# Final output phase: the last row block is computed in two column halves in separate PSUM banks, with its own LayerNorm tail

A Trainium2 kernel in raw Bass, reviewed for correctness before it was run.

## The reference

~~~python
import numpy as np
import jax
import jax.numpy as jnp
def _softmax(x, axis=-1):
    return jax.nn.softmax(x, axis=axis)
def _gelu(x):
    return jax.nn.gelu(x, approximate=True)
def _silu(x):
    return jax.nn.silu(x)
def _sigmoid(x):
    return jax.nn.sigmoid(x)
def _layernorm(x, axis=-1, eps=1e-05):
    m = jnp.mean(x, axis=axis, keepdims=True)
    v = jnp.var(x, axis=axis, keepdims=True)
    return (x - m) / jnp.sqrt(v + eps)
def _scatter_add(tgt, idx, src, axis=0):
    return tgt.at[idx].add(src)
def _segment_sum(src, seg, n):
    return jax.ops.segment_sum(src, seg, n)
kernel_name = 'mk_adj_resnorm_d2_adj_r2_7b6e1e'
def setup_inputs(seed: int=0):
    np.random.seed(seed)
    _w = jnp.asarray
    def _rec_inputs():
        import jax
        import jax.numpy as jnp
        _gk = jax.random.key(seed)
        x = 0.5 + 0.2887 * jax.random.normal(jax.random.fold_in(_gk, 1), (2048, 512), jnp.float32)
        _a = jax.random.bernoulli(jax.random.fold_in(_gk, 2), 0.00390625, (2048, 2048))
        _a = jnp.logical_or(_a, jnp.swapaxes(_a, -1, -2))
        _a = jnp.logical_or(_a, jnp.eye(2048, dtype=bool))
        _af = _a.astype(jnp.float32)
        _af = _af * jax.random.uniform(jax.random.fold_in(_gk, 3), (2048, 2048), jnp.float32, 0.05, 1)
        adj = _af
        return (x, adj)
    x, adj = _rec_inputs()
    def _L0_gnn_setup():
        import jax, jax.numpy as jnp
        import numpy as np
        NBITS = 4
        N_NODES = 4096
        IN_F = 512
        OUT_F = 512
        def _act_quant(x, alpha, b):
            n = float(2 ** b - 1)
            xd = x / alpha
            xc = jnp.minimum(xd, 1.0)
            xq = jnp.round(xc * n) / n
            return xq * alpha
        def _weight_quant(w, alpha, b):
            n = float(2 ** b - 1)
            wd = w / alpha
            wc = jnp.clip(wd, -1.0, 1.0)
            wq = jnp.round(jnp.abs(wc) * n) / n * jnp.sign(wc)
            return wq * alpha
        key = jax.random.key(seed)
        k1, k2, k3 = jax.random.split(key, 3)
        stdv = 1.0 / np.sqrt(OUT_F)
        inp = {'input': jax.random.uniform(k1, (N_NODES, IN_F), dtype=jnp.float32), 'adj': jax.random.uniform(k2, (N_NODES, N_NODES), dtype=jnp.float32), 'adj_scaling_factor': jnp.float32(2.0), 'weight': jax.random.uniform(k3, (IN_F, OUT_F), minval=-stdv, maxval=stdv, dtype=jnp.float32), 'wgt_alpha': jnp.float32(3.0), 'act_alpha': jnp.float32(1.0), 'act_alpha2': jnp.float32(1.0)}
        return inp
    _L0_gnn_all = _L0_gnn_setup()
    _L0_gnn_in = {k: v for k, v in _L0_gnn_all.items() if k in ('adj_scaling_factor', 'weight', 'wgt_alpha', 'act_alpha', 'act_alpha2')}
    del _L0_gnn_all
    def _L1_gnn_setup():
        import jax, jax.numpy as jnp
        import numpy as np
        N = 4096
        D = 512
        def adjacent_mat(adj):
            adj = adj + jnp.eye(adj.shape[0], dtype=adj.dtype)
            deg = jnp.sum(adj, axis=1)
            dinv = jnp.where(deg > 0, deg ** (-0.5), 0.0).astype(adj.dtype)
            return dinv[:, None] * adj * dinv[None, :]
        key = jax.random.key(seed)
        k1, k2 = jax.random.split(key)
        x = jax.random.normal(k1, (N, D), dtype=jnp.float32)
        Coefficient2 = 1e-08 * jnp.ones((N, N), dtype=jnp.float32)
        A = jax.random.uniform(k2, (N, N), dtype=jnp.float32)
        return {'x': x, 'Coefficient2': Coefficient2, 'A': A}
    _L1_gnn_all = _L1_gnn_setup()
    _L1_gnn_in = {k: v for k, v in _L1_gnn_all.items() if k in ()}
    del _L1_gnn_all
    return {'x': x, 'adj': adj, 'L0_gnn_adj_scaling_factor': _L0_gnn_in['adj_scaling_factor'], 'L0_gnn_weight': _L0_gnn_in['weight'], 'L0_gnn_wgt_alpha': _L0_gnn_in['wgt_alpha'], 'L0_gnn_act_alpha': _L0_gnn_in['act_alpha'], 'L0_gnn_act_alpha2': _L0_gnn_in['act_alpha2']}
def reference(x, adj, L0_gnn_adj_scaling_factor, L0_gnn_weight, L0_gnn_wgt_alpha, L0_gnn_act_alpha, L0_gnn_act_alpha2):
    import jax
    import jax.numpy as jnp
    def _L0_gnn_ref(input, adj, adj_scaling_factor, weight, wgt_alpha, act_alpha, act_alpha2):
        import jax, jax.numpy as jnp
        import numpy as np
        NBITS = 4
        N_NODES = 4096
        IN_F = 512
        OUT_F = 512
        def _act_quant(x, alpha, b):
            n = float(2 ** b - 1)
            xd = x / alpha
            xc = jnp.minimum(xd, 1.0)
            xq = jnp.round(xc * n) / n
            return xq * alpha
        def _weight_quant(w, alpha, b):
            n = float(2 ** b - 1)
            wd = w / alpha
            wc = jnp.clip(wd, -1.0, 1.0)
            wq = jnp.round(jnp.abs(wc) * n) / n * jnp.sign(wc)
            return wq * alpha
        bit = NBITS
        wb = bit - 1
        mean = jax.lax.stop_gradient(jnp.mean(weight))
        std = jax.lax.stop_gradient(jnp.std(weight, ddof=1))
        w_norm = (weight - mean) / std
        weight_q = _weight_quant(w_norm, wgt_alpha, wb)
        x = _act_quant(input, act_alpha, bit)
        wgt_delta = wgt_alpha / (2 ** (bit - 1) - 1)
        act_delta = act_alpha / (2 ** bit - 1)
        support = jnp.matmul(x / act_delta, weight_q / wgt_delta)
        support = support * act_delta * wgt_delta
        support = jax.nn.relu(support)
        support_q = _act_quant(support, act_alpha2, bit)
        support_delta = act_alpha2 / (2 ** bit - 1)
        output = jnp.matmul(adj / adj_scaling_factor, support_q / support_delta)
        return output * adj_scaling_factor * support_delta
    def _L1_gnn_ref(x, Coefficient2, A):
        import jax, jax.numpy as jnp
        import numpy as np
        N = 4096
        D = 512
        def adjacent_mat(adj):
            adj = adj + jnp.eye(adj.shape[0], dtype=adj.dtype)
            deg = jnp.sum(adj, axis=1)
            dinv = jnp.where(deg > 0, deg ** (-0.5), 0.0).astype(adj.dtype)
            return dinv[:, None] * adj * dinv[None, :]
        A_c = jax.lax.stop_gradient(A)
        adj = adjacent_mat((A_c + A_c.T) * 0.5)
        y = Coefficient2 @ adj
        y = y @ x
        return y
    x = _layernorm(x + _L0_gnn_ref(x, adj, L0_gnn_adj_scaling_factor, L0_gnn_weight, L0_gnn_wgt_alpha, L0_gnn_act_alpha, L0_gnn_act_alpha2), axis=-1)
    x = _layernorm(x + _L1_gnn_ref(x, adj, adj), axis=-1)
    return x
_drawn_inputs = setup_inputs
def setup_inputs(seed=0):
    import zlib
    import numpy as np
    out = dict(_drawn_inputs(seed))
    spreads = {}
    factors = {}
    for name, (base, spread) in spreads.items():
        noise = np.random.default_rng([zlib.crc32(name.encode()), seed]).standard_normal(out[name].shape)
        drawn = base * np.exp(spread * noise) if base else spread * noise
        out[name] = jnp.asarray(drawn.astype(out[name].dtype))
    for name, factor in factors.items():
        out[name] = (out[name] * factor).astype(out[name].dtype)
    return out
~~~

## The kernel before

This version passed the check below.

Parts that the change does not touch are left out, as marked.

~~~python
from contextlib import ExitStack
import concourse.bass as bass
from concourse import mybir
F32 = mybir.dt.float32
F32R = mybir.dt.float32r
F16 = mybir.dt.float16
U8 = mybir.dt.uint8
I32 = mybir.dt.int32
ALU = mybir.AluOpType
ACT = mybir.ActivationFunctionType
AX = mybir.AxisListType
RMAX = bass.bass_isa.ReduceOp.max
RADD = bass.bass_isa.ReduceOp.add
P = 128
MAGIC = 1.5 * 2.0 ** 23
EXPONENT = 0x7F800000
TOP = 2.0 ** 14
ZS = 2.0 ** 11
US = 2.0 ** 5
EPS = 1e-5
BITS_A = 15.0
BITS_W = 7.0
SF, ALPHA_W, ALPHA_A, ALPHA_A2 = range(4)
def build(nc, x, adj, sf, weight, wgt_alpha, act_alpha, act_alpha2, out):
    N, F = x.shape
    NB = N // P
    FC = F // P
    J = 4
    NS = NB // J
    LOADS = [(0, 2), (2, 2), (4, 4), (8, 4), (12, 4)]
    H = NB // 2
    NZP = NB - J
    AT0 = 4
    LEAD = 4
# ... lines 35 to 38 left out
    WARM = 45
    WN = F * F
# ... lines 41 to 46 left out
    x1_d = nc.dram_tensor("x1_scratch", (NB, P, F), F32, kind="Internal").ap()
    u_d = nc.dram_tensor("u_scratch", (H, P, 2, F), F16, kind="Internal").ap()
    with ExitStack() as ctx:
        def sb(name, shape, dt):
            return ctx.enter_context(nc.sbuf_tensor(name, shape, dt))
        def sem(name):
            return ctx.enter_context(nc.semaphore(name))
# ... lines 54 to 73 left out
        rmax = sb("rmax", [P, 2 * J], F32)
        rmx = sb("rmx", [P, 3], F32)
        cst = sb("cst", [P, 2], F32)
        pow2 = sb("pow2", [P, NS], F32)
        s_a = sb("s_a", [P, NS], F32)
        inv_a = sb("inv_a", [P, NS], F32)
        c2 = sb("c2", [P, NS], F32)
        c4 = sb("c4", [P, NS], F32)
        rowsum = sb("rowsum", [P, NB], F32)
        colsum = sb("colsum", [P, NB, NS], F32)
        deg = sb("deg", [P, NB], F32)
        degm = sb("degm", [P, NB], F32)
        dpow = sb("dpow", [P, NB], F32)
        dinv = sb("dinv", [P, NB], F32)
        dz = sb("dz", [P, NB], F32)
        eu = sb("eu", [P, NB], F32)
        nhalf = sb("nhalf", [P, NB], F32)
        bsc = sb("bsc", [P, 4], F32)
        bst = sb("bst", [P, 6], F32)
        mv = sb("mv", [P, 2, 2], F32)
        rv = sb("rv", [P, 2, 3], F32)
        with nc.sbuf_tensor("wi", [P, FC, F], F32R) as wi, nc.sbuf_tensor("xit", [P, 2, 2, F], F32R) as xit:
            pass
        sa = sb("sa", [P, 2, H, P], F32)
        bb = sb("bb", [P, 2, 2, H, P], F16)
        xz = bb[:, :, :, :, :].rearrange("p a t k c -> p (a t k c)").bitcast(F32).rearrange(
            "p (s f) -> p s f", s=4)
        xr = at_hi[:, :, N // 2:N].bitcast(F32)
        t1 = at_lo[:, 2:4, N // 2:N].bitcast(F32)
        wr = at_lo[:, 6:6 + FC, N // 2:N].bitcast(F32)
        ps = ctx.enter_context(nc.psum_tensor("ps", [P, 8, 512], F32))
        OUT, XT, TB = 0, 2, 4
        par_zero = sem("par_zero")
        ident_zero = sem("ident_zero")
        ident_done = sem("ident_done")
        consts = sem("consts")
        ld_par = sem("ld_par")
        ld_w = [sem(f"ld_w{c}") for c in range(FC)]
        ld_x = [sem(f"ld_x{g}") for g in range(len(LOADS))]
        ld_nat = [sem(f"ld_nat{j}") for j in range(J)]
        ld_xe = [sem(f"ld_xe{i}") for i in range(2)]
        ld_xz = [sem(f"ld_xz{i}") for i in range(4)]
        ld_sa = [sem(f"ld_sa{i}") for i in range(2)]
# ... lines 117 to 147 left out
        rs_done = sem("rs_done")
        bs_done = sem("bs_done")
        mv_done = sem("mv_done")
        ve_done = sem("ve_done")
        rstd_done = sem("rstd_done")
        nmr_done = sem("nmr_done")
        ln_out = sem("ln_out")
        dg_step = sem("dg_step")
        dg_pow = sem("dg_pow")
        dg_done = sem("dg_done")
        zph = sem("zph")
        zp_done = sem("zp_done")
        zdh = sem("zdh")
        zd_done = sem("zd_done")
        add1 = sem("add1")
        add2 = sem("add2")
        diag = sem("diag")
        bh_done = sem("bh_done")
        b_done = sem("b_done")
        half_used = sem("half_used")
        uh_done = sem("uh_done")
        def bank(n):
            return ps[:, n % 2, :] if isinstance(n, int) else ps[:, bass.ds(n % 2, 1), :].rearrange("p a f -> p (a f)")
        N2, N3, N4 = NB, 2 * NB, 3 * NB
        block = ctx.enter_context(nc.Block())
        @block.sync
        def _(sp):
            for c in range(FC):
                sp.dma_start(wr[:, c, :], w_v[:, c, :]).then_inc(ld_w[c], 16)
            sp.wait_ge(par_zero, 1)
            for i, a in enumerate((sf, wgt_alpha, act_alpha, act_alpha2)):
                sp.dma_start(par[0:1, i:i + 1], a.rearrange("(a b) -> a b", a=1)).then_inc(ld_par, 16)
            for g, (b, n) in enumerate(LOADS):
                sp.dma_start(xr[:, b:b + n, :], x_rows[:, b:b + n, :]).then_inc(ld_x[g], 16)
            for j in range(J):
                sp.dma_start(nat[:, j, :], adj_rows[j]).then_inc(ld_nat[j], 16)
            for i in range(2):
                sp.dma_start(xe[:, i, :], x_blk[i]).then_inc(ld_xe[i], 16)
            def store_x1(m, i):
                sp.wait_ge(ln_out, LN0 + m + 1)
                sp.dma_start(x1_d[m], x1t[:, i, :]).then_inc(st_x1[i], 16)
            def load_x(m, i):
                sp.wait_ge(out_free, N2 + m - 1)
                sp.dma_start(xe[:, i, :], x_blk[m]).then_inc(ld_xe[i], 16)
            def superblock(S):
                sp.wait_ge(at_done, AT0 + S * NB + NB)
# ... lines 194 to 206 left out
            for i in range(2):
                sp.wait_ge(st_x1[i], ST0 + 16 * (NZP // 2))
            for k in range(4):
                sp.dma_start(xz[:, k, :], x1_d[k]).then_inc(ld_xz[k], 16)
# ... lines 211 to 221 left out
            def load_half(i, h):
                sp.wait_ge(b_done, 2 * i + h - 1)
                sp.dma_start(sa[:, h, :, :], adj_half[h, :, :, bass.ts(i, P)]).then_inc(ld_sa[h], 16)
            load_half(1, 0)
            store_x1(NZP + 2, 0)
# ... lines 227 to 232 left out
            load_half(H, 1)
            with sp.Fori(H + 1, NB) as i:
                load_half(i, 0)
                load_half(i, 1)
            for i in range(2):
                sp.wait_ge(st_x1[i], ST0 + 16 * (NB // 2))
                sp.dma_start(xe[:, i, :], x1_d[i]).then_inc(ld_xe[i], 16)
            sp.wait_ge(out_ready, N4)
            sp.wait_ge(st_u, 16 * (H - 1))
            for k in range(H - 1):
                sp.dma_start(z[:, H + k, :, :], u_d[k]).then_inc(ld_u[k], 16)
            sp.wait_ge(st_u, 16 * H)
            sp.dma_start(z[:, NB - 1, :, :], u_d[H - 1]).then_inc(ld_u[H - 1], 16)
            def final(m, b, i, more):
                sp.wait_ge(ln_out, LN0 + m + 1)
                sp.dma_start(out_blk[b], x1t[:, i, :]).then_inc(st_x1[i], 16)
                if more:
                    sp.wait_ge(out_free, N4 + b + 1)
                    sp.dma_start(xe[:, i, :], x1_d[b + 2]).then_inc(ld_xe[i], 16)
            with sp.Fori(0, NB // 2 - 1) as g:
                for i in range(2):
                    final(NB + 2 * g + i, 2 * g + i, i, True)
            for i in range(2):
                final(2 * NB - 2 + i, NB - 2 + i, i, False)
            for i in range(2):
                sp.wait_ge(st_x1[i], ST0 + 16 * NB)
        @block.gpsimd
        def _(pool):
            nc.gpsimd.memset(par[:, :], 0.0).then_inc(par_zero, 1)
            nc.gpsimd.memset(ident[:, :], 0.0).then_inc(ident_zero, 1)
            nc.gpsimd.memset(cst[:, 0:1], EPS).then_inc(consts, 1)
            nc.gpsimd.memset(cst[:, 1:2], 0.0).then_inc(consts, 1)
            nc.gpsimd.memset(nhalf[:, :], -0.5).then_inc(consts, 1)
            nc.gpsimd.memset(mv[:, :, :], 0.0).then_inc(ln_out, LN0)
            nc.gpsimd.memset(colsum[:, :, :], 0.0).then_inc(at_done, AT0)
            nc.gpsimd.memset(rowsum[:, :], 0.0).then_inc(rs_done, RS0)
            for i in range(2):
                nc.gpsimd.memset(rv[:, i, :], 0.0).then_inc(st_x1[i], ST0)
            pool.wait_ge(ident_zero, 1)
            nc.gpsimd.affine_select(out=ident[:, :], in_=ident[:, :], compare_op=ALU.not_equal, fill=1.0,
                                    base=0, pattern=[[-1, P]], channel_multiplier=1).then_inc(ident_done, 1)
            pool.wait_ge(ld_par, 64)
            nc.gpsimd.partition_all_reduce(parb[:, :], par[:, :], P, RADD).then_inc(par_all, 1)
            pool.wait_ge(w_mom, 1)
            nc.gpsimd.partition_all_reduce(wst[:, 3:4], wst[:, 0:1], P, RADD).then_inc(w_tot, 1)
            pool.wait_ge(w_step, 3)
            nc.gpsimd.partition_all_reduce(wst[:, 4:5], wst[:, 2:3], P, RADD).then_inc(w_tot, 1)
            pool.wait_ge(w_step, 4)
            pool.wait_ge(consts, 3)
            nc.gpsimd.tensor_tensor(wst[:, 6:7], wst[:, 5:6], nhalf[:, 0:1], ALU.pow).then_inc(w_tot, 1)
            def levels(b):
                pool.wait_ge(x_clip, b + 1)
                nc.gpsimd.tensor_scalar(xr[:, b, :], xr[:, b, :], BITS_A, MAGIC, ALU.mult, ALU.add).then_inc(x_int, 1)
            for b in range(H):
                levels(b)
            def largest(S):
                pool.wait_ge(rmx_part, S + 1)
                nc.gpsimd.tensor_tensor(rmx[:, 2:3], rmx[:, 0:1], cst[:, 1:2], ALU.add).then_inc(rmx_copy, 1)
                pool.wait_ge(consts, 3)
                pool.wait_ge(rmx_copy, S + 1)
                nc.gpsimd.partition_all_reduce(rmx[:, 1:2], rmx[:, 2:3], P, RMAX).then_inc(rmx_all, 1)
            for b in range(NB):
                pool.wait_ge(clip_done, b + 1)
                nc.gpsimd.tensor_scalar(q_sb[:, b, :], t1[:, b % 2, :], 1.0, -MAGIC, ALU.mult, ALU.add).then_inc(q_done, 1)
                if b == NB - 3:
                    largest(0)
                if b + H < NB:
                    levels(b + H)
            def rstd(m, i):
                pool.wait_ge(mv_done, m + 1)
                nc.gpsimd.tensor_tensor(rv[:, i, 0:1], mv[:, i, 1:2], cst[:, 0:1], ALU.add).then_inc(ve_done, 1)
                pool.wait_ge(ve_done, m + 1)
                nc.gpsimd.tensor_tensor(rv[:, i, 1:2], rv[:, i, 0:1], nhalf[:, 0:1], ALU.pow).then_inc(rstd_done, 1)
                pool.wait_ge(consts, 3)
                pool.wait_ge(rstd_done, m + 1)
                nc.gpsimd.tensor_scalar(rv[:, i, 2:3], mv[:, i, 0:1], rv[:, i, 1:2], -1.0,
                                        ALU.mult, ALU.mult).then_inc(nmr_done, 1)
            with pool.Fori(0, NS - 1) as S:
                for j in range(J - 1):
                    rstd(S * J + j, j % 2)
                largest(S + 1)
                rstd(S * J + J - 1, (J - 1) % 2)
            pool.wait_ge(dg_step, NS + 6)
            nc.gpsimd.tensor_tensor(dpow[:, :], degm[:, :], nhalf[:, :], ALU.pow).then_inc(dg_pow, 1)
            for j in range(J):
                rstd(NZP + j, j % 2)
            with pool.Fori(H, NB) as i:
                pool.wait_ge(out_free, N3 + i + 1)
                pool.dma_start(u_d[i - H], u_st).then_inc(st_u, 16)
            with pool.Fori(0, NB // 2) as g:
                for i in range(2):
                    rstd(NB + 2 * g + i, i)
        @block.scalar
        def _(act):
            def x_hi(b, i):
                act.wait_ge(xt_done, b + 1)
                if not isinstance(b, int) or b >= 2:
                    act.wait_ge(out_ready, b - 1)
                nc.scalar.activation(xit[:, i, 0, :], ps[:, XT + i, :], ACT.Copy, bias=-MAGIC).then_inc(xh_done, 1)
            def relu(b, i):
                act.wait_ge(out_ready, b + 1)
                if not isinstance(b, int) or b >= 2:
                    act.wait_ge(q_done, b - 1)
                else:
                    act.wait_ge(par_step, 4)
                nc.scalar.activation(t1[:, i, :], ps[:, OUT + i, :], ACT.Relu, scale=c1[:, 0:1]).then_inc(out_free, 1)
            def weight_int(c):
                act.wait_ge(w_level, c + 1)
                nc.scalar.activation(wi[:, c, :], wr[:, c, :], ACT.Copy, bias=-MAGIC).then_inc(wi_done, 1)
            act.wait_ge(w_step, 1)
            for c in range(FC):
# ... lines 344 to 365 left out
            def sum_rows(S, j):
                act.wait_ge(ld_nat[j], 16 * S + 16)
                act.wait_ge(rs_done, RS0 + S * J + j)
                nc.scalar.activation(dump[:, :], nat[:, j, :], ACT.Copy,
                                     accum_out=rowsum[:, bass.ds(S * J + j, 1)]).then_inc(rs_done, 1)
            def normalise(m, i, used):
                act.wait_ge(nmr_done, m + 1)
                act.wait_ge(st_x1[i], used)
                nc.scalar.activation(x1t[:, i, :], ts[:, i, :], ACT.Identity, scale=rv[:, i, 1:2],
                                     bias=rv[:, i, 2:3]).then_inc(ln_out, 1)
            def split_adj(S, first):
                act.wait_ge(sc_done, S + 1)
                for k in range(NB):
                    at_high(S, k)
                    if k == 3 * NB // 4 - 1 and not first:
                        normalise(S * J - 1, (J - 1) % 2, ST0 + 32 * S - 16)
            def superblock(S, first):
                split_adj(S, first)
                if first:
# ... lines 385 to 402 left out
            def z_here(j):
                k = NZP + j
                act.wait_ge(ln_out, LN0 + k + 1)
                nc.scalar.activation(z[:, k, 0, :], x1t[:, j % 2, :], ACT.Copy, scale=dz[:, k:k + 1]).then_inc(zdh, 1)
            def last_norm(j):
                if j >= 2:
# ... lines 409 to 427 left out
            act.wait_ge(dg_done, 1)
            act.wait_ge(at_done, AT0 + NS * NB)
            for k in range(0, 4):
                z_back(k)
# ... lines 432 to 439 left out
            act.wait_ge(zp_done, NZP - 2)
            b_high(0, 0, True)
            act.wait_ge(zp_done, NZP)
            b_high(0, 1, False)
            last_norm(2)
            z_here(2)
            last_norm(3)
            z_here(3)
            with act.Fori(1, H) as i:
                b_high(i, 0, True)
                u_high(i - 1, q_u[:, bass.ds(i - 1, 1), 0, :].rearrange("p a f -> p (a f)"))
                b_high(i, 1, False)
            b_high(H, 0, False)
            u_high(H - 1, q_u[:, H - 1, 0, :])
            b_high(H, 1, True)
            act.wait_ge(zd_done, J)
            act.wait_ge(st_x1[0], ST0 + 16 * (NB // 2))
            b_high(H + 1, 0, False)
            u_high(H, u_st[:, 0, :])
            b_high(H + 1, 1, True)
            with act.Fori(H + 2, NB) as i:
                b_high(i, 0, False)
                u_staged(i - 1)
                b_high(i, 1, True)
            u_staged(NB - 1)
            act.wait_ge(st_u, 16 * H)
            with act.Fori(0, NB // 2) as g:
                for i in range(2):
                    normalise(NB + 2 * g + i, i, ST0 + 16 * (NB // 2) + 16 * g)
        @block.vector
        def _(dve):
            def step(s, n, ins):
                ins.then_inc(s, 1)
                dve.wait_ge(s, n)
            for c in range(FC):
                dve.wait_ge(ld_w[c], 16)
                nc.vector.bn_stats(wbn[:, c, :], wr[:, c, :]).then_inc(w_stat, 1)
            dve.wait_ge(w_stat, FC)
            nc.vector.bn_aggr(wst[:, 0:2], wbn[:, :, :].rearrange("p c s -> p (c s)")).then_inc(w_mom, 1)
            dve.wait_ge(par_all, 1)
            step(par_step, 1, nc.vector.reciprocal(pinv[:, :], parb[:, :]))
            dve.wait_ge(w_tot, 1)
            step(w_step, 1, nc.vector.tensor_scalar(wst[:, 3:4], wst[:, 3:4], -1.0 / P, None, ALU.mult))
            step(w_step, 2, nc.vector.tensor_scalar(wst[:, 2:3], wst[:, 0:1], wst[:, 3:4], None, ALU.add))
            nc.vector.scalar_tensor_tensor(out=wst[:, 2:3], in0=wst[:, 2:3], scalar=wst[:, 2:3],
                                           in1=wst[:, 1:2], op0=ALU.mult, op1=ALU.add).then_inc(w_step, 1)
            def clip_x(b, blocks):
                for g, (first, _) in enumerate(LOADS):
                    if first == b:
                        dve.wait_ge(ld_x[g], 16)
                v = xr[:, b:b + blocks, :]
                nc.vector.tensor_scalar(v, v, pinv[:, ALPHA_A:ALPHA_A + 1], 1.0, ALU.mult,
                                        ALU.min).then_inc(x_clip, blocks)
            clip_x(0, 1)
            dve.wait_ge(w_tot, 2)
# ... lines 495 to 504 left out
            def x_lo(b, i):
                dve.wait_ge(xh_done, b + 1)
                nc.vector.scalar_tensor_tensor(out=xit[:, i, 1, :], in0=ps[:, XT + i, :], scalar=-MAGIC,
                                               in1=xit[:, i, 0, :].bitcast(F32), op0=ALU.add,
                                               op1=ALU.subtract).then_inc(xl_done, 1)
            dve.wait_ge(w_tot, 3)
            step(w_step, 5, nc.vector.tensor_scalar(wst[:, 7:8], wst[:, 6:7], pinv[:, ALPHA_W:ALPHA_W + 1], BITS_W,
# ... lines 512 to 516 left out
            def level_w(c):
                dve.wait_ge(w_top, c + 1)
                nc.vector.tensor_scalar(wr[:, c, :], wr[:, c, :], -BITS_W, MAGIC, ALU.max, ALU.add).then_inc(w_level, 1)
            scale_w(0)
            scale_w(1)
# ... lines 522 to 531 left out
            def row_max(S, j):
                dve.wait_ge(ld_nat[j], 16 * S + 16)
                nc.vector.tensor_reduce(rmax[:, 2 * j:2 * j + 2],
                                        nat[:, j, :].rearrange("p (h n) -> p h n", h=2), AX.X, ALU.max,
                                        apply_absolute_value=True).then_inc(rmax_done, 1)
            def scales(S):
                def col(t):
# ... lines 539 to 547 left out
                nc.vector.tensor_scalar(col(c2), col(inv_a), k2[:, 0:1], None, ALU.mult)
                nc.vector.tensor_scalar(col(c4), col(inv_a), 1.0 / US, None, ALU.mult).then_inc(sc_done, 1)
            def clip(b, i):
                dve.wait_ge(out_free, b + 1)
                nc.vector.tensor_scalar(t1[:, i, :], t1[:, i, :], BITS_A, MAGIC, ALU.min, ALU.add).then_inc(clip_done, 1)
            clip_x(4, 2)
            def pair(g, rows):
# ... lines 555 to 567 left out
            clip_x(10, 2)
            pair(2, False)
            clip_x(12, 2)
            clip_x(14, 2)
            for g in range(G0, G0 + J):
                dve.wait_ge(ld_nat[g - G0], 16)
                pair(g, True)
            with dve.Fori(G0 + J, NB // 2) as g:
                pair(g, False)
            scales(0)
            clip(NB - 2, 0)
            clip(NB - 1, 1)
            def at_low(S, k):
                dve.wait_ge(ah_done, S * NB + k + 1)
                nc.vector.scalar_tensor_tensor(out=at_lo[:, k, bass.ts(S, J * P)], in0=ps[:, TB + k % 4, :],
                                               scalar=s_a[:, bass.ds(S, 1)], in1=at_hi[:, k, bass.ts(S, J * P)],
                                               op0=ALU.mult, op1=ALU.subtract).then_inc(at_done, 1)
            def residual(m, n, i, scale):
                dve.wait_ge(out_ready, n + 1)
                dve.wait_ge(ld_xe[i], 16 * (m // 2) + 16)
                dve.wait_ge(ln_out, LN0 + m - 1)
                nc.vector.scalar_tensor_tensor(out=ts[:, i, :], in0=ps[:, OUT + i, :], scalar=scale,
                                               in1=xe[:, i, :], op0=ALU.mult, op1=ALU.add).then_inc(out_free, 1)
            def statistics(m, n, i):
                dve.wait_ge(out_free, n + 1)
                nc.vector.bn_stats(bst[:, :], ts[:, i, :]).then_inc(bs_done, 1)
            def mean_var(m, i):
                dve.wait_ge(consts, 3)
                dve.wait_ge(bs_done, m + 1)
                nc.vector.bn_aggr(mv[:, i, :], bst[:, :]).then_inc(mv_done, 1)
            def moments(m, n, i, scale):
                residual(m, n, i, scale)
                statistics(m, n, i)
                mean_var(m, i)
            def add_high(i, h):
                dve.wait_ge(ld_sa[h], 16 * i + 16)
                nc.vector.scalar_tensor_tensor(out=sa[:, h, :, :], in0=at_hi[:, H * h:H * h + H, bass.ts(i, P)],
                                               scalar=inv_a[:, bass.ds(i // J, 1)], in1=sa[:, h, :, :],
                                               op0=ALU.mult, op1=ALU.add).then_inc(add1, 1)
            def add_low(i, h, diagonal):
                n = 2 * i + h
                dve.wait_ge(add1, n + 1)
                nc.vector.scalar_tensor_tensor(out=sa[:, h, :, :], in0=at_lo[:, H * h:H * h + H, bass.ts(i, P)],
                                               scalar=inv_a[:, bass.ds(i // J, 1)], in1=sa[:, h, :, :],
                                               op0=ALU.mult, op1=ALU.add).then_inc(add2, 1)
                if diagonal:
                    dve.wait_ge(add2, n + 1)
                    d = sa[:, h, bass.ds(i - H * h, 1), :].rearrange("p a c -> p (a c)")
                    nc.vector.scalar_tensor_tensor(out=d, in0=ident[:, :], scalar=2.0, in1=d, op0=ALU.mult,
                                                   op1=ALU.add).then_inc(diag, 1)
            def split_block(S, k, first):
                at_low(S, k)
                m, n, i = S * J - 1, N2 + S * J - 1, (J - 1) % 2
                if k == 3 and not first:
                    residual(m, n, i, c2[:, bass.ds(S - 1, 1)])
                if k == 6 and not first:
                    statistics(m, n, i)
                if k == 7 and not first:
                    mean_var(m, i)
            def superblock(S, first):
                for k in range(NB):
                    split_block(S, k, first)
# ... lines 630 to 643 left out
            def degree_term(S, others):
                if S > 0:
                    dve.wait_ge(dg_step, 4 + S)
                nc.vector.scalar_tensor_tensor(out=deg[:, :], in0=colsum[:, :, S], scalar=inv_a[:, S:S + 1],
                                               in1=others, op0=ALU.mult, op1=ALU.add).then_inc(dg_step, 1)
            for k in range(NB):
                split_block(NS - 1, k, False)
                if k == 9:
                    nc.vector.tensor_reduce(bsc[:, 0:1], pow2[:, :], AX.X, ALU.max).then_inc(dg_step, 1)
                elif k == 10:
                    dve.wait_ge(dg_step, 1)
                    nc.vector.tensor_scalar(bsc[:, 0:1], bsc[:, 0:1], 4.0, 2.0, ALU.mult, ALU.add).then_inc(dg_step, 1)
                elif k == 11:
                    dve.wait_ge(dg_step, 2)
# ... lines 658 to 669 left out
            degree_term(NS - 1, deg[:, :])
            dve.wait_ge(dg_step, NS + 4)
            step(dg_step, NS + 5, nc.vector.tensor_scalar(deg[:, :], deg[:, :], 0.5, 1.0, ALU.mult, ALU.add))
            nc.vector.tensor_scalar(degm[:, :], deg[:, :], 1e-30, None, ALU.max).then_inc(dg_step, 1)
            def z_back(k):
                dve.wait_ge(zph, k + 1)
                nc.vector.scalar_tensor_tensor(out=z[:, k, 1, :], in0=xz[:, k % 4, :], scalar=dz[:, k:k + 1],
                                               in1=z[:, k, 0, :], op0=ALU.mult, op1=ALU.subtract).then_inc(zp_done, 1)
            def z_here(j):
                k = NZP + j
                dve.wait_ge(zdh, j + 1)
                nc.vector.scalar_tensor_tensor(out=z[:, k, 1, :], in0=x1t[:, j % 2, :], scalar=dz[:, k:k + 1],
                                               in1=z[:, k, 0, :], op0=ALU.mult, op1=ALU.subtract).then_inc(zd_done, 1)
            def add_half(i, h, diagonal):
                add_high(i, h)
                add_low(i, h, diagonal)
            def b_low(i, h):
                dve.wait_ge(bh_done, 2 * i + h + 1)
                nc.vector.scalar_tensor_tensor(out=bb[:, h, 1, :, :], in0=sa[:, h, :, :], scalar=bsc[:, 2:3],
                                               in1=bb[:, h, 0, :, :], op0=ALU.mult,
                                               op1=ALU.subtract).then_inc(b_done, 1)
            def u_low(i, hi, lo):
                dve.wait_ge(uh_done, i + 1)
                nc.vector.scalar_tensor_tensor(out=lo, in0=bank(i), scalar=eu[:, bass.ds(i, 1)], in1=hi,
                                               op0=ALU.mult, op1=ALU.subtract).then_inc(out_free, 1)
            def last_residual(j):
                residual(NZP + j, N2 + NZP + j, j % 2, c2[:, NS - 1:NS])
# ... lines 697 to 724 left out
            z_here(2)
            add_low(1, 0, True)
            z_here(3)
            def rest_of_strip(i, first, hi, lo):
                add_high(i, 1)
                b_low(i, 0)
                add_low(i, 1, not first)
                u_low(i - 1, hi, lo)
                b_low(i, 1)
            def strip(i, first, hi, lo):
                add_half(i, 0, first)
                rest_of_strip(i, first, hi, lo)
            def u_block(i, t):
                return q_u[:, bass.ds(i, 1), t, :].rearrange("p a f -> p (a f)")
            rest_of_strip(1, True, q_u[:, 0, 0, :], q_u[:, 0, 1, :])
            with dve.Fori(2, H) as i:
                strip(i, True, u_block(i - 1, 0), u_block(i - 1, 1))
            strip(H, False, q_u[:, H - 1, 0, :], q_u[:, H - 1, 1, :])
            with dve.Fori(H + 1, NB) as i:
                strip(i, False, u_st[:, 0, :], u_st[:, 1, :])
            u_low(NB - 1, u_st[:, 0, :], u_st[:, 1, :])
            with dve.Fori(0, NS) as S:
                for j in range(J):
                    moments(NB + S * J + j, N4 + S * J + j, j % 2, c4[:, bass.ds(S, 1)])
        @block.tensor
        def _(pe):
            pe.wait_ge(ident_done, 1)
            def keep_warm(n):
                for _ in range(n):
                    nc.tensor.transpose(ps[:, TB, 0:P], ident[:, :], ident[:, :])
            keep_warm(WARM)
            def turn_x(b):
                pe.wait_ge(x_int, b + 1)
                if b >= 2:
                    pe.wait_ge(xl_done, b - 1)
                for c in range(FC):
                    mm = nc.tensor.transpose(ps[:, XT + b % 2, c * P:(c + 1) * P], xr[:, b, c * P:(c + 1) * P],
                                             ident[:, :])
                mm.then_inc(xt_done, 1)
            def times_w(b):
                pe.wait_ge(xl_done, b + 1)
                if b >= 2:
                    pe.wait_ge(out_free, b - 1)
                for c in range(FC):
                    if b == 0:
                        pe.wait_ge(wi_done, c + 1)
                    if c == FC // 2 and 0 < b < NB - 2:
                        turn_x(b + 2)
                    for t in range(2):
                        mm = nc.tensor.matmul(ps[:, OUT + b % 2, :], xit[:, b % 2, t, c * P:(c + 1) * P],
                                              wi[:, c, :], start=(c + t == 0), stop=(c == FC - 1 and t == 1))
                mm.then_inc(out_ready, 1)
            def turn_adj(S, k):
                pe.wait_ge(at_done, S * NB + k + 1)
                for j in range(J):
                    if k == 0:
                        pe.wait_ge(ld_nat[j], 16 * S + 16)
                    mm = nc.tensor.transpose(ps[:, TB + k % 4, j * P:(j + 1) * P], nat[:, j, k * P:(k + 1) * P],
                                             ident[:, :])
                mm.then_inc(tb_ready, 1)
            turn_x(0)
            keep_warm(WARM // 10)
# ... lines 787 to 794 left out
            def superblock(S, last):
                for j in range(J):
                    pe.wait_ge(out_free, N2 + S * J + j - 1)
                    for k in range(NB):
                        if j == 0:
                            if k + LEAD < NB:
                                turn_adj(S, k + LEAD)
                            pe.wait_ge(at_done, AT0 + S * NB + k + 1)
                            pe.wait_ge(q_done, k + 1)
                        if j == J - 1 and k == NB - 4 and not last:
                            for kk in range(LEAD):
                                turn_adj(S + 1, kk)
                        for a in (at_hi, at_lo):
                            mm = nc.tensor.matmul(ps[:, OUT + j % 2, :], a[:, k, bass.ts(S * J + j, P)],
                                                  q_sb[:, k, :], start=(k == 0 and a is at_hi),
                                                  stop=(k == NB - 1 and a is at_lo))
                    mm.then_inc(out_ready, 1)
            with pe.Fori(0, NS - 1) as S:
                superblock(S, False)
            superblock(NS - 1, True)
            def times_z(i, parity, first):
                pe.wait_ge(out_free, N3 + i - 1)
                for h in range(2):
                    pe.wait_ge(b_done, 2 * i + h + 1)
                    for kk in range(H):
                        k = h * H + kk
                        if first and k >= NZP:
                            pe.wait_ge(zd_done, k - NZP + 1)
                        for a, t in ((0, 0), (0, 1), (1, 0)):
                            mm = nc.tensor.matmul(ps[:, OUT + parity, :], bb[:, h, a, kk, :], z[:, k, t, :],
                                                  start=(k == 0 and a + t == 0), stop=(k == NB - 1 and a == 1))
                    mm.then_inc(half_used if h == 0 else out_ready, 1)
            times_z(0, 0, True)
            times_z(1, 1, False)
            with pe.Fori(1, NB // 2) as g:
                times_z(2 * g, 0, False)
                times_z(2 * g + 1, 1, False)
            def times_u(g, first):
                for i in range(2):
                    pe.wait_ge(out_free, N4 + 2 * g + i - 1)
                    for k in range(NB):
                        if first and i == 0:
                            if k < H:
                                pe.wait_ge(out_free, N3 + k + 1)
                            else:
                                pe.wait_ge(ld_u[k - H], 16)
                        u = q_u[:, k, :, :] if k < H else z[:, k, :, :]
                        for a, t in ((at_hi, 0), (at_hi, 1), (at_lo, 0)):
                            mm = nc.tensor.matmul(ps[:, OUT + i, :], a[:, k, bass.ts(2 * g + i, P)], u[:, t, :],
                                                  start=(k == 0 and a is at_hi and t == 0),
                                                  stop=(k == NB - 1 and a is at_lo))
                    mm.then_inc(out_ready, 1)
            times_u(0, True)
            with pe.Fori(1, NB // 2) as g:
                times_u(g, False)
_INS = ["x", "adj", "L0_gnn_adj_scaling_factor", "L0_gnn_weight", "L0_gnn_wgt_alpha", "L0_gnn_act_alpha",
        "L0_gnn_act_alpha2"]
def kernel(**inputs):
    import numpy as _np
    import concourse.bacc as _bacc
    from concourse import mybir as _mybir
    from concourse.bass_utils import run_bass_kernel_spmd as _run
    nc = _bacc.Bacc("TRN2", target_bir_lowering=False, num_devices=1)
    arrays, args = {}, []
    for name in _INS:
        a = _np.ascontiguousarray(inputs[name])
        arrays[f"in_{name}_dram"] = a
        args.append(nc.dram_tensor(f"in_{name}_dram", a.shape, _mybir.dt.from_np(a.dtype), kind="ExternalInput").ap())
    args.append(nc.dram_tensor("out_0_dram", inputs["x"].shape, _mybir.dt.float32, kind="ExternalOutput").ap())
    build(nc, *args)
    r = _run(nc, [arrays], core_ids=[0])
    return r.results[0]["out_0_dram"]
~~~

## The change

The change shortens the serial tail after the last matmul. The last 128-row block is computed as two 256-column halves in two PSUM banks that are idle by then, so the Vector engine can do the residual add and statistics of the first half while the Tensor engine computes the second. The two sets of statistics are merged by one `bn_aggr`. The last normalisation runs on the Vector engine as subtract-then-multiply, which drops the negative-mean-times-rstd step on GpSimd and the hop to the Scalar engine.

~~~diff
--- before.py
+++ after.py
@@ -88,9 +88,9 @@
         dz = sb("dz", [P, NB], F32)
         eu = sb("eu", [P, NB], F32)
         nhalf = sb("nhalf", [P, NB], F32)
         bsc = sb("bsc", [P, 4], F32)
-        bst = sb("bst", [P, 6], F32)
+        bst = sb("bst", [P, 12], F32)
         mv = sb("mv", [P, 2, 2], F32)
         rv = sb("rv", [P, 2, 3], F32)
         with nc.sbuf_tensor("wi", [P, FC, F], F32R) as wi, nc.sbuf_tensor("xit", [P, 2, 2, F], F32R) as xit:
             pass
@@ -165,8 +165,12 @@
         bh_done = sem("bh_done")
         b_done = sem("b_done")
         half_used = sem("half_used")
         uh_done = sem("uh_done")
+        half_ready = sem("half_ready")
+        half_sum = sem("half_sum")
+        last_rstd = sem("last_rstd")
+        last_out = sem("last_out")
         def bank(n):
             return ps[:, n % 2, :] if isinstance(n, int) else ps[:, bass.ds(n % 2, 1), :].rearrange("p a f -> p (a f)")
         N2, N3, N4 = NB, 2 * NB, 3 * NB
         block = ctx.enter_context(nc.Block())
@@ -251,10 +255,11 @@
                     sp.dma_start(xe[:, i, :], x1_d[b + 2]).then_inc(ld_xe[i], 16)
             with sp.Fori(0, NB // 2 - 1) as g:
                 for i in range(2):
                     final(NB + 2 * g + i, 2 * g + i, i, True)
-            for i in range(2):
-                final(2 * NB - 2 + i, NB - 2 + i, i, False)
+            final(2 * NB - 2, NB - 2, 0, False)
+            sp.wait_ge(last_out, 1)
+            sp.dma_start(out_blk[NB - 1], x1t[:, 1, :]).then_inc(st_x1[1], 16)
             for i in range(2):
                 sp.wait_ge(st_x1[i], ST0 + 16 * NB)
         @block.gpsimd
         def _(pool):
@@ -318,11 +323,16 @@
                 rstd(NZP + j, j % 2)
             with pool.Fori(H, NB) as i:
                 pool.wait_ge(out_free, N3 + i + 1)
                 pool.dma_start(u_d[i - H], u_st).then_inc(st_u, 16)
-            with pool.Fori(0, NB // 2) as g:
+            with pool.Fori(0, NB // 2 - 1) as g:
                 for i in range(2):
                     rstd(NB + 2 * g + i, i)
+            rstd(2 * NB - 2, 0)
+            pool.wait_ge(mv_done, 2 * NB)
+            nc.gpsimd.tensor_tensor(rv[:, 1, 0:1], mv[:, 1, 1:2], cst[:, 0:1], ALU.add).then_inc(ve_done, 1)
+            pool.wait_ge(ve_done, 2 * NB)
+            nc.gpsimd.tensor_tensor(rv[:, 1, 1:2], rv[:, 1, 0:1], nhalf[:, 0:1], ALU.pow).then_inc(last_rstd, 1)
         @block.scalar
         def _(act):
             def x_hi(b, i):
                 act.wait_ge(xt_done, b + 1)
@@ -462,11 +472,12 @@
                 u_staged(i - 1)
                 b_high(i, 1, True)
             u_staged(NB - 1)
             act.wait_ge(st_u, 16 * H)
-            with act.Fori(0, NB // 2) as g:
+            with act.Fori(0, NB // 2 - 1) as g:
                 for i in range(2):
                     normalise(NB + 2 * g + i, i, ST0 + 16 * (NB // 2) + 16 * g)
+            normalise(2 * NB - 2, 0, ST0 + 16 * (NB - 1))
         @block.vector
         def _(dve):
             def step(s, n, ins):
                 ins.then_inc(s, 1)
@@ -589,13 +600,13 @@
                 nc.vector.scalar_tensor_tensor(out=ts[:, i, :], in0=ps[:, OUT + i, :], scalar=scale,
                                                in1=xe[:, i, :], op0=ALU.mult, op1=ALU.add).then_inc(out_free, 1)
             def statistics(m, n, i):
                 dve.wait_ge(out_free, n + 1)
-                nc.vector.bn_stats(bst[:, :], ts[:, i, :]).then_inc(bs_done, 1)
+                nc.vector.bn_stats(bst[:, 0:6], ts[:, i, :]).then_inc(bs_done, 1)
             def mean_var(m, i):
                 dve.wait_ge(consts, 3)
                 dve.wait_ge(bs_done, m + 1)
-                nc.vector.bn_aggr(mv[:, i, :], bst[:, :]).then_inc(mv_done, 1)
+                nc.vector.bn_aggr(mv[:, i, :], bst[:, 0:6]).then_inc(mv_done, 1)
             def moments(m, n, i, scale):
                 residual(m, n, i, scale)
                 statistics(m, n, i)
                 mean_var(m, i)
@@ -742,11 +753,28 @@
             strip(H, False, q_u[:, H - 1, 0, :], q_u[:, H - 1, 1, :])
             with dve.Fori(H + 1, NB) as i:
                 strip(i, False, u_st[:, 0, :], u_st[:, 1, :])
             u_low(NB - 1, u_st[:, 0, :], u_st[:, 1, :])
-            with dve.Fori(0, NS) as S:
+            with dve.Fori(0, NS - 1) as S:
                 for j in range(J):
                     moments(NB + S * J + j, N4 + S * J + j, j % 2, c4[:, bass.ds(S, 1)])
+            for j in range(J - 1):
+                moments(2 * NB - J + j, N4 + NB - J + j, j % 2, c4[:, NS - 1:NS])
+            dve.wait_ge(ld_xe[1], 16 * NB)
+            dve.wait_ge(ln_out, LN0 + 2 * NB - 2)
+            for h in range(2):
+                c = slice(h * F // 2, (h + 1) * F // 2)
+                dve.wait_ge(half_ready, h + 1)
+                nc.vector.scalar_tensor_tensor(out=ts[:, 1, c], in0=ps[:, TB + h, c], scalar=c4[:, NS - 1:NS],
+                                               in1=xe[:, 1, c], op0=ALU.mult, op1=ALU.add).then_inc(half_sum, 1)
+                dve.wait_ge(half_sum, h + 1)
+                nc.vector.bn_stats(bst[:, 6 * h:6 * h + 6], ts[:, 1, c]).then_inc(bs_done, 1)
+            dve.wait_ge(bs_done, 2 * NB + 1)
+            nc.vector.bn_aggr(mv[:, 1, :], bst[:, :]).then_inc(mv_done, 1)
+            dve.wait_ge(last_rstd, 1)
+            dve.wait_ge(st_x1[1], ST0 + 16 * (NB - 1))
+            nc.vector.tensor_scalar(x1t[:, 1, :], ts[:, 1, :], mv[:, 1, 0:1], rv[:, 1, 1:2], ALU.subtract,
+                                    ALU.mult).then_inc(last_out, 1)
         @block.tensor
         def _(pe):
             pe.wait_ge(ident_done, 1)
             def keep_warm(n):
@@ -828,10 +856,10 @@
             times_z(1, 1, False)
             with pe.Fori(1, NB // 2) as g:
                 times_z(2 * g, 0, False)
                 times_z(2 * g + 1, 1, False)
-            def times_u(g, first):
-                for i in range(2):
+            def times_u(g, first, blocks):
+                for i in range(blocks):
                     pe.wait_ge(out_free, N4 + 2 * g + i - 1)
                     for k in range(NB):
                         if first and i == 0:
                             if k < H:
@@ -843,11 +871,21 @@
                             mm = nc.tensor.matmul(ps[:, OUT + i, :], a[:, k, bass.ts(2 * g + i, P)], u[:, t, :],
                                                   start=(k == 0 and a is at_hi and t == 0),
                                                   stop=(k == NB - 1 and a is at_lo))
                     mm.then_inc(out_ready, 1)
-            times_u(0, True)
-            with pe.Fori(1, NB // 2) as g:
-                times_u(g, False)
+            times_u(0, True, 2)
+            with pe.Fori(1, NB // 2 - 1) as g:
+                times_u(g, False, 2)
+            times_u(NB // 2 - 1, False, 1)
+            for h in range(2):
+                c = slice(h * F // 2, (h + 1) * F // 2)
+                for k in range(NB):
+                    u = q_u[:, k, :, c] if k < H else z[:, k, :, c]
+                    for a, t in ((at_hi, 0), (at_hi, 1), (at_lo, 0)):
+                        mm = nc.tensor.matmul(ps[:, TB + h, c], a[:, k, N - P:N], u[:, t, :],
+                                              start=(k == 0 and a is at_hi and t == 0),
+                                              stop=(k == NB - 1 and a is at_lo))
+                mm.then_inc(half_ready, 1)
 _INS = ["x", "adj", "L0_gnn_adj_scaling_factor", "L0_gnn_weight", "L0_gnn_wgt_alpha", "L0_gnn_act_alpha",
         "L0_gnn_act_alpha2"]
 def kernel(**inputs):
     import numpy as _np
~~~

## The check

The check is the build for the chip, then a run in the instruction-level simulator with its race detector on. The run must end, and the outputs must be finite and agree with the reference within bounds. The ways it can end:

A. it passes
B. a data race: two accesses to the same memory (SBUF, PSUM or DRAM) that nothing orders, a PSUM bank conflict among them
C. a semaphore race: a wait that different increments can meet, or an increment or clear that is not ordered with a wait and can change what the wait sees
D. deadlock or hang: instructions wait on each other for ever, whether the build finds the cycle, the simulator stops, or the run times out
E. NaN or inf turns up in an output or on the way
F. wrong values: finite, but they differ from the reference by more than the check allows
G. a read of memory that was never written or still holds another tile's data, or an access out of bounds
H. the build refuses the kernel: no space, an operand or instruction that the hardware rules do not allow, or a check of the builder such as low-precision accumulation
I. the chip stops the program with an error

## The review, before the run

Constants: NB=16, J=4, NS=4, N4=48. The last block is b=15, m=31, slot 1.

**PSUM.** Half h goes to `ps[:, TB + h, c]`, which is banks 4 and 5. Their last users were the adjacency transposes, read by `at_high` and `at_low`. PE waited `at_done` up to AT0+64 in the last `superblock`, and `at_low` itself waits `ah_done`, so both readers are finished. No new wait is needed before the first half. Each half sits in its own bank and has one `start` and one `stop`. Vector reads bank 4 only after `half_ready` 1, when PE has moved to bank 5. Bank 0 (block 14) is separate. Safe.

**PE counts.** `times_u(7, False, 1)` waits `out_free` 61, the residual of block 12, which last used bank 0. The `ld_u` and `q_u` waits were already met in `times_u(0, True, 2)`. `N - P:N` is block 15, and its scale `c4[:, NS - 1:NS]` is right.

**`out_free` and `out_ready`.** Both now stop at 63. The highest waits are 63, in `residual` and `statistics` for m=30. SP needs at most N4+14=62. Nobody waits for 64.

**`ts` and `xe`, slot 1.** The explicit waits are `ln_out` LN0+30 (`normalise(29)` has read `ts`) and `ld_xe[1]` 256. They equal what `residual(31)` would have used. SP still loads `x1_d[15]` in the loop at g=6, i=1.

**`bst`.** Columns 0:6 were last read by `bn_aggr` for m=30. The new `bn_stats` follows a Vector add whose `half_sum` is awaited, the same pattern the old code used with `out_free`. `bs_done` goes 31, 32, 33, and the wait is `2 * NB + 1` = 33. Merging two six-value groups with one `bn_aggr` matches the weight path through `wbn`. Both halves hold 256 elements.

**`mv` and `rv`, slot 1.** Their old readers are the GpSimd steps for m=29 and `normalise(29)`. Vector has waited LN0+30 before it writes `mv`. GpSimd then waits `mv_done` 32, so its writes to `rv` inherit that order. `ve_done` reaches 32 from 31 earlier steps plus this one. Vector reads `rv[:, 1, 1:2]` after `last_rstd`, which also covers its own `mv` write through `mv_done`.

**`x1t`, slot 1.** The previous reader is the store of block 13. `st_x1[1]` is then ST0+16·(8+7)=ST0+240, exactly the new Vector wait. The final store follows `last_out`, so it cannot help satisfy that wait. It brings the count to ST0+256, as SP's last wait needs.

**Scalar engine.** Seven loop trips cover m=16..29, then `normalise(30, 0, ST0+240)`. Slot 0 has eight earlier stores and seven final ones by then. `nmr_done` reaches 31 and `ln_out` reaches LN0+31, which `final(30)` waits for.

**GpSimd.** The loop covers m=16..29, `rstd(30, 0)` follows, then the tail. No count is skipped.

**Numerics and operands.** (ts − mean)·rstd is the same LayerNorm. The Trainium skill's VectorE page requires two per-partition scalars of one instruction to share a dtype, and both are fp32. The add has a single PSUM input, the PSUM page's limit for Vector. A 256-column fp32 output fits one bank.

**Least trust.** The growth of `bst` by 24 bytes per partition, because SBUF is heavily aliased and some allocations are not shown. The visible buffers, with plausible aliasing, leave at most on the order of a kilobyte or two. The aliasing of `wi`/`xit` with `sa`/`bb` survives, because all of them are allocated after `bst` and shift together. The second place is the bare start of the half matmuls, closed by the `at_done` argument above.

Chances: A 89%, B 3%, C 2%, D 1%, E 1%, F 1%, G 1%, H 2%, I 0%.

Forecast: A

## The result

The version passed the check.

## An earlier try

An earlier version of this change failed with a semaphore race:

~~~text
SemaphoreRace: DVE (I-2298) increments semaphore 171:ln_out from 33 to 34 and is not ordered after SP (I-326)'s wait for it >= 33, which can be met by Activation (I-1252) (incremented it to 33) and also by this update: on hardware the wait may pass after either.
~~~

From that version to this one:

~~~diff
--- before.py
+++ after.py
@@ -163,18 +163,19 @@
         add2 = sem("add2")
         diag = sem("diag")
         bh_done = sem("bh_done")
         b_done = sem("b_done")
         half_used = sem("half_used")
         uh_done = sem("uh_done")
         half_ready = sem("half_ready")
         half_sum = sem("half_sum")
         last_rstd = sem("last_rstd")
+        last_out = sem("last_out")
         def bank(n):
             return ps[:, n % 2, :] if isinstance(n, int) else ps[:, bass.ds(n % 2, 1), :].rearrange("p a f -> p (a f)")
         N2, N3, N4 = NB, 2 * NB, 3 * NB
         block = ctx.enter_context(nc.Block())
         @block.sync
         def _(sp):
             for c in range(FC):
                 sp.dma_start(wr[:, c, :], w_v[:, c, :]).then_inc(ld_w[c], 16)
             sp.wait_ge(par_zero, 1)
@@ -249,20 +250,21 @@
             def final(m, b, i, more):
                 sp.wait_ge(ln_out, LN0 + m + 1)
                 sp.dma_start(out_blk[b], x1t[:, i, :]).then_inc(st_x1[i], 16)
                 if more:
                     sp.wait_ge(out_free, N4 + b + 1)
                     sp.dma_start(xe[:, i, :], x1_d[b + 2]).then_inc(ld_xe[i], 16)
             with sp.Fori(0, NB // 2 - 1) as g:
                 for i in range(2):
                     final(NB + 2 * g + i, 2 * g + i, i, True)
-            for i in range(2):
-                final(2 * NB - 2 + i, NB - 2 + i, i, False)
+            final(2 * NB - 2, NB - 2, 0, False)
+            sp.wait_ge(last_out, 1)
+            sp.dma_start(out_blk[NB - 1], x1t[:, 1, :]).then_inc(st_x1[1], 16)
             for i in range(2):
                 sp.wait_ge(st_x1[i], ST0 + 16 * NB)
         @block.gpsimd
         def _(pool):
             nc.gpsimd.memset(par[:, :], 0.0).then_inc(par_zero, 1)
             nc.gpsimd.memset(ident[:, :], 0.0).then_inc(ident_zero, 1)
             nc.gpsimd.memset(cst[:, 0:1], EPS).then_inc(consts, 1)
             nc.gpsimd.memset(cst[:, 1:2], 0.0).then_inc(consts, 1)
             nc.gpsimd.memset(nhalf[:, :], -0.5).then_inc(consts, 1)
@@ -765,19 +767,19 @@
                 nc.vector.scalar_tensor_tensor(out=ts[:, 1, c], in0=ps[:, TB + h, c], scalar=c4[:, NS - 1:NS],
                                                in1=xe[:, 1, c], op0=ALU.mult, op1=ALU.add).then_inc(half_sum, 1)
                 dve.wait_ge(half_sum, h + 1)
                 nc.vector.bn_stats(bst[:, 6 * h:6 * h + 6], ts[:, 1, c]).then_inc(bs_done, 1)
             dve.wait_ge(bs_done, 2 * NB + 1)
             nc.vector.bn_aggr(mv[:, 1, :], bst[:, :]).then_inc(mv_done, 1)
             dve.wait_ge(last_rstd, 1)
             dve.wait_ge(st_x1[1], ST0 + 16 * (NB - 1))
             nc.vector.tensor_scalar(x1t[:, 1, :], ts[:, 1, :], mv[:, 1, 0:1], rv[:, 1, 1:2], ALU.subtract,
-                                    ALU.mult).then_inc(ln_out, 1)
+                                    ALU.mult).then_inc(last_out, 1)
         @block.tensor
         def _(pe):
             pe.wait_ge(ident_done, 1)
             def keep_warm(n):
                 for _ in range(n):
                     nc.tensor.transpose(ps[:, TB, 0:P], ident[:, :], ident[:, :])
             keep_warm(WARM)
             def turn_x(b):
                 pe.wait_ge(x_int, b + 1)
~~~

## Which parts matter

Each of these was run through the same check:

- the change without its part at lines 322 to 469 (from `with pool.Fori(0, NB // 2) as g:`) of the kernel before: deadlocked ("DeadlockException: Deadlock detected! / simulate(): machine quiescent with 5 timeline(s) still parked — deadlock: /   core 0 I-2283: parked on SemWait { wait: SyncWait { sync_type: semaphore, id: 188, ant_name: Some("last_rstd"), wait_mode: sem_ge_imm, wait_value: Some(1), wait_reg: None }, receive_overhead_ns: 11 }")
- the change without its part at lines 597 to 749 (from `nc.vector.bn_aggr(mv[:, i, :], bst[:, :]).then_inc(mv_done, 1)`) of the kernel before: read memory that it had not written, or went out of bounds ("RuntimeError: Attempt to read data for sbuf tensor bst (id: 39) accessed memory that's partially uninitialized")

## Why

**The completion count of the normalised block.** The earlier try decides this place. There the last `tensor_scalar` on Vector ended in `.then_inc(ln_out, 1)`, and the race detector reported an increment "from 33 to 34" against SP's wait for 33.

The numbers fit `LN0` = 2. `normalise(30)` on the Scalar engine brings `ln_out` to LN0+31 = 33, and `final(2 * NB - 2, ...)` waits for that value.

In that try Vector's waits on other engines in the tail were `ld_xe[1]`, `ln_out` LN0+30 = 32, `half_ready`, `last_rstd` and `st_x1[1]`. None of these comes after `normalise(30)`. GpSimd's `rstd(30, 0)` feeds that normalisation but does not wait for it. Vector could therefore have made the count 33 first, and SP could have stored `x1t[:, 0, :]` before block 14 was in it.

The passing version ends in `.then_inc(last_out, 1)`, and SP has `sp.wait_ge(last_out, 1)`. That semaphore has one increment and one wait. After the initial memset, only the Scalar engine raises `ln_out` in the code shown.

**The hand-off to GpSimd.** Vector stops at `dve.wait_ge(last_rstd, 1)`, which stands before its `last_out` increment. On GpSimd the `last_rstd` increment stands after `mv_done` 32, which Vector's `bn_aggr` has already given by then.

With the GpSimd and Scalar part left out, nothing increments `last_rstd`. The run deadlocked, and the printed waiter is parked on exactly that semaphore. SP's wait for `last_out` lies behind Vector's wait.

**The statistics buffer.** `bst` grew to 12 columns, and ordinary blocks must use only `bst[:, 0:6]` in both the write and the read. The run with the Vector part from `bn_aggr` onward left out kept the six-column write but read `bst[:, :]`. It failed on partially uninitialised `bst`.

In the passing code the full read comes only after both halves are written: `dve.wait_ge(bs_done, 2 * NB + 1)`, with counts 31, 32, 33. A wait for 32 would not cover the second `bn_stats`. That slip was not run.

**The PSUM banks.** The halves go to `ps[:, TB + h, c]`, banks 4 and 5. Vector reads bank 4 after `half_ready` 1, when PE's remaining writes go to bank 5. Two halves in one bank would have put a Vector read beside a PE write there. That was not run.

The first half matmul has no wait of its own. PE had already waited `at_done` up to AT0+64 in the last `superblock`, and each `at_low` that raises it waits for `ah_done` first.

**Reuse of slot 1.** `ts` is free at `ln_out` LN0+30, after `normalise(29)`. `x1t` is free at `st_x1[1]` = ST0+240, which is the store of block 13. The store of block 15 follows `last_out`, so it cannot satisfy that wait.

**Dropped counts.** `out_free` and `out_ready` now end at 63. The highest remaining wait is 63, in `residual` and `statistics` for m=30.

**Not settled.** No run took out the bank choice, the `st_x1[1]` wait or the `bs_done` value by itself; the run without the Vector part dropped its whole tail and failed on `bst`. Those arguments rest on the code and on the pass. The deadlock message reports five parked timelines but prints one, so the other four are not identified.

## On a chip

The pass does not show that the split saves time on a chip; no measurement is shown. On bank conflicts, the Trainium skill's PSUM page says that two engines on one bank and quadrant at once raise an error on trn2, and the code avoids this in the tail by giving each half its own bank and a `half_ready` wait.

## The review in hindsight

The forecast was right. What decided it was the count for each semaphore in the tail: `st_x1[1]` at ST0+240 as "exactly the new Vector wait", `bs_done` at 33, and no waiter left for `out_free` 64. The bank argument through `at_done` also closed the one place with no new wait.

There is one real gap. The review says "The final store follows `last_out`, so it cannot help satisfy that wait" and that `ln_out` reaches LN0+31, "which `final(30)` waits for". It does not ask why `last_out` exists. The riskiest point of this change is a second engine finishing work that another engine used to count on `ln_out`, and the earlier try failed exactly there. Listing which engines increment `ln_out` and `last_out` would have closed this part of letter C by a line of code.

The remark that the buffers leave at most "on the order of a kilobyte or two" was an estimate that depends on allocations not shown. The successful build settles that the kernel fits.

## What to carry to other kernels

When the last trip of a loop moves to another engine, give its completion its own semaphore, or prove that the new increment cannot stand in for an earlier increment in meeting a wait that the earlier one is meant to satisfy. When a shared buffer is widened for one special trip, narrow every ordinary write and read of it together, because a full-width read can then meet bytes that the ordinary trip did not write. When a trip is peeled off, check that each new wait has its increment on the engine that is meant to give it.
